# A change to a kernel

A Trainium2 kernel in Tile for eight cores. Each change is traced through the code before it is run; then its result is given, and at the end why.

## The inputs

From the reference program:

~~~python
kernel_name = 'mk_recurrent_d1_jaxref_r8_b316b1'
~~~

The reference program's inputs, by name, type and shape, before any split over the cores:

~~~text
L0_attn_u: bfloat16 [4, 256, 256]
L0_attn_W_in: bfloat16 [1156, 256]
L0_attn_W_conv: bfloat16 [640, 1, 4]
L0_attn_b_conv: bfloat16 [640]
L0_attn_dt_bias: bfloat16 [4]
L0_attn_A_log: bfloat16 [4]
L0_attn_D: bfloat16 [4]
L0_attn_norm_w: bfloat16 [512]
L0_attn_W_out: bfloat16 [256, 512]
L0_ffn_wg: bfloat16 [256, 8]
L0_ffn_fc1_w: bfloat16 [8, 256, 1024]
L0_ffn_fc1_b: bfloat16 [8, 1024]
L0_ffn_fc2_w: bfloat16 [8, 1024, 256]
L0_ffn_fc2_b: bfloat16 [8, 256]
~~~

## The kernel

This version passes the check below. Parts that the changes do not touch are left out, as marked.

~~~python
import concourse.bass as bass
import concourse.tile as tile
from concourse import mybir
from concourse.libnrt import PhysicalAddress, get_dma_mask_from_physical, logical_to_physical_core_id
BF = mybir.dt.bfloat16
F32 = mybir.dt.float32
ACT = mybir.ActivationFunctionType
ALU = mybir.AluOpType
AX = mybir.AxisListType
ET = mybir.EngineType
GROUPS = [list(range(8))]
COLS = ((0, 128), (128, 256))
def input_shard_spec():
    e8 = ("core_a", "core_b", "hbm")
    return {
        "L0_ffn_fc1_w": (e8, None, None),
        "L0_ffn_fc1_b": (e8, None),
        "L0_ffn_fc2_w": (e8, None, None),
        "L0_ffn_fc2_b": (e8, None),
        "L0_attn_dt_bias": ("hbm",),
        "L0_attn_A_log": ("hbm",),
        "L0_attn_D": ("hbm",),
        "L0_attn_norm_w": ("hbm",),
        "L0_attn_W_out": (None, "hbm"),
    }
def route(arm, r):
    chip = arm.logical - arm.logical % 8
    here = logical_to_physical_core_id(arm.logical, arm.node_id_4, trn_type="TRN2")
    there = logical_to_physical_core_id(chip + r, arm.node_id_4, trn_type="TRN2")
    pa = PhysicalAddress.from_phys(there, node_id=arm.node_id_4)
    return dict(pid=pa.pnc, routing_id=pa.rid, dma_engine_mask=get_dma_mask_from_physical(here, there))
def lanes(arm, src, dst):
    chip = arm.logical - arm.logical % 8
    a, b = (logical_to_physical_core_id(chip + r, arm.node_id_4, trn_type="TRN2") for r in (src, dst))
    return get_dma_mask_from_physical(a, b).bit_count()
def kernel(tc, ins, outs):
# ... lines 37 to 40 left out
    V, S, G, T = nc.vector, nc.scalar, nc.gpsimd, nc.tensor
    with tc.sbuf_pool(name="sb", bufs=1) as sb, tc.psum_pool(name="ps", bufs=1) as ps:
        def pst(tag, name, shape=(128, 512), dtype=F32):
            return ps.tile(list(shape), dtype, name=name, tag=tag, bufs={"t": 2, "l": 1, "g": 2, "m": 3}[tag])
        def sbt(name, shape, dtype=BF):
            return sb.tile(list(shape), dtype, name=name)
# ... lines 47 to 50 left out
        winz = sbt("winz", [128, 2, 256])
        wdt = sbt("wdt", [2, 256])
        wcv = sbt("wcv", [128, 5, 4])
        fc1 = sbt("fc1", [128, 2, 1024])
        fc2 = sbt("fc2", [128, 8, 256])
        wout = sbt("wout", [128, 2, 256])
        nwr = sbt("nwr", [2, 128])
        dpar = sbt("dpar", [128, 2])
        alog = sbt("alog", [128, 2])
        dtb = sbt("dtb", [128, 2])
        b1 = sbt("b1", [128, 8])
        b2 = sbt("b2", [128, 256])
        bcv = sbt("bcv", [1, 640])
        ident = sbt("ident", [128, 128])
        ustr = sbt("ustr", [128, 128])
        lstr = sbt("lstr", [128, 128])
        n256 = sbt("n256", [128, 128])
        maskn = sbt("maskn", [128, 128])
        iota = sbt("iota", [128, 256])
        uif = sbt("uif", [128, 128])
        zero = sbt("zero", [128, 512])
        ones = sbt("ones", [128, 256])
        mean_w = sbt("mean_w", [128, 128])
        epst = sbt("epst", [128, 1], F32)
# ... lines 75 to 79 left out
        bcx = sbt("bcx", [128, 384])
# ... lines 81 to 86 left out
        full = sbt("full", [128, 8, 256])
        def bc128(ap):
            return ap[:].unsqueeze(0).to_broadcast([128, 2])
        G.memset(b2[:], 0.0)
# ... lines 91 to 111 left out
        ENG = {ET.PE, ET.Activation, ET.DVE, ET.Pool}
        with tc.manual_schedule(engines=ENG):
# ... lines 114 to 126 left out
            V.memset(xpre[:, :, 0:4], 0.0)
            V.memset(bcx[:], 0.0)
            csb = sbt("csb", [128, 2, 128])
            V.memset(csb[:], 0.0)
            wgs = sbt("wgs", [128, 2, 3, 10])
            V.memset(wgs[:, :, 0, 9:10], 1.0)
            V.memset(wgs[:, :, 1:3, 9:10], 0.0)
            vpid = nc.vector.partition_id()
            notme = sbt("notme", [128, 8], F32)
            V.memset(notme[:], 1.0)
            V.tensor_copy(out=notme[:, bass.ds(vpid, 1)], in_=c01[:, 0:1])
            vb = vpid // 2
            ppid = nc.tensor.partition_id()
            pb = ppid // 2
            pp = ppid % 2
            def tri(out_, in_, step, cm, op, fill, n=128):
                G.affine_select(out=out_, in_=in_, pattern=[[step, n]], compare_op=op, fill=fill, base=0, channel_multiplier=cm)
            tri(ident[:], ones[:, 0:128], -1, 1, ALU.is_equal, 0.0)
            G.iota(iota[:], pattern=[[1, 256]], base=-256, channel_multiplier=0, allow_small_or_imprecise_dtypes=True)
            tri(ustr[:], ones[:, 0:128], 1, -1, ALU.is_gt, 0.0)
            tri(lstr[:], ones[:, 0:128], -1, 1, ALU.is_gt, 0.0)
            G.tensor_scalar(out=n256[:], in0=ident[:], scalar1=-256.0, scalar2=None, op0=ALU.mult)
            tri(uif[:], ones[:, 0:128], 1, -1, ALU.is_ge, 0.0)
            t2 = sbt("t2", [128, 2])
            G.tensor_tensor(out=t2[:], in0=ident[:, 0:2], in1=ident[:, 2:4], op=ALU.add)
            G.tensor_tensor(out=t2[:], in0=t2[:], in1=ident[:, 4:6], op=ALU.add)
            sel = sbt("sel", [128, 2, 128])
            G.tensor_copy(out=sel[:], in_=t2[:].unsqueeze(2).to_broadcast([128, 2, 128]))
            G.tensor_scalar(out=maskn[:], in0=lstr[:], scalar1=-1e30, scalar2=None, op0=ALU.mult)
            dz = pst("m", "dz")
            def dummy(n, w=512):
                for _ in range(n):
                    T.matmul(dz[:, 0:w], zero[:, 0:128], zero[:, 0:w], start=True, stop=True)
            dummy(2)
            st = sbt("st", [128, 8, 6], F32)
            xT = sbt("xT", [128, 2, 1024])
            lg_sb = sbt("lgs", [128, 8, 10], F32)
            def x_t(q, e):
                tp = pst("t" if q < 2 else "m", f"xtp{q}", (128, 2, 256), BF)
                for k in range(2):
                    for jj in range(2):
                        T.transpose(tp[:, k, jj * 128:(jj + 1) * 128], x[:, 2 * q + jj, k * 128:(k + 1) * 128], ident[:])
                if e is S:
                    S.copy(out=xT[:, :, q * 256:(q + 1) * 256], in_=tp[:])
                else:
                    V.tensor_copy(out=xT[:, :, q * 256:(q + 1) * 256], in_=tp[:])
            def stats(j):
                V.bn_stats(out=st[:, j, :], in_=x[:, j, :])
            x_t(0, S)
# ... lines 176 to 193 left out
            lg = pst("l", "lg", (128, 8, 30))
            def logits(q):
                for j in (2 * q, 2 * q + 1):
                    for k in range(2):
                        T.matmul(lg[:, j, :], xT[:, k, j * 128:(j + 1) * 128], wgs[:, k].rearrange("p t e -> p (t e)"),
                                 start=(k == 0), stop=(k == 1))
# ... lines 200 to 208 left out
            sj = sbt("sj", [128, 256])
            def square(j):
                S.activation(out=sj[:], in_=x[:, j, :], func=ACT.Square, accum_out=ss[:, j - 4:j - 3])
            for k in range(2):
                T.transpose(wbp[:, k, 256:384], winx[:, 2, k * 128:(k + 1) * 128], ident[:])
            wdr = sbt("wdr", [128, 2, 2], F32)
            wds = sbt("wds", [128, 2, 2, 2])
            wdmS = sbt("wdmS", [128, 2], F32)
            square(4)
            S.copy(out=wdT[:], in_=wbp[:, :, 384:386])
            square(5)
            for j in range(6, 8):
                square(j)
            dummy(4)
            V.tensor_reduce(out=lg_sb[:], in_=lg[:].rearrange("p n (t e) -> p n e t", t=3), axis=AX.X, op=ALU.add)
            gt = sbt("gt", [128, 8, 8])
            V.tensor_tensor(out=gt[:], in0=lg_sb[:, :, 0:8], in1=lg_sb[:, :, 8:9].to_broadcast([128, 8, 8]), op=ALU.is_gt)
            smv = lg_sb[:, 4:8, 9:10]
            V.tensor_scalar(out=st[:, 4:8, 1:2], in0=smv, scalar1=1.0 / 256.0, scalar2=None, op0=ALU.mult)
            mu = sbt("mu", [128, 8, 1], F32)
            df = sbt("df", [128, 8, 1], F32)
# ... lines 230 to 259 left out
            P = sbt("P", [128, 8, 256])
            def onehot(e, j):
                e.tensor_scalar(out=P[:, j, :], in0=iota[:], scalar1=posc[:, j:j + 1], scalar2=None, op0=ALU.is_equal)
            V.tensor_tensor(out=m2[:], in0=m2[:], in1=df[:], op=ALU.add)
            onehot(G, 7)
            onehot(V, 0)
            for k in range(2):
                for t in range(2):
                    T.transpose(wbp[:, k, t * 128:(t + 1) * 128], winx[:, t, k * 128:(k + 1) * 128], ident[:])
            dt_p = pst("m", "dt_p", (128, 2, 4))
            S.activation(out=lv[:], in_=m2[:, :, 0], func=ACT.Ln, scale=1.0 / 256.0, bias=epst[:])
            S.activation(out=rs[:], in_=lv[:], func=ACT.Exp, scale=-0.5)
            aug = sbt("aug", [128, 8, 6])
            S.copy(out=aug[:, :, 0], in_=rs[:])
            S.copy(out=winT[:, :, 256:640], in_=wbp[:, :, 0:384])
            wcx = sbt("wcx", [128, 3, 4])
            S.copy(out=wcx[:, 2, :], in_=wcv[:, 4, :])
            S.copy(out=wcx[:, 0:2, :], in_=wcv[:, bass.ds(apar * 2, 2), :])
            S.copy(out=bcx[0:1, 0:256], in_=bcv[:, bass.ds(apar * 256, 256)])
            S.copy(out=bcx[0:1, 256:384], in_=bcv[:, 512:640])
            aexp = sbt("aexp", [128, 2], F32)
            S.activation(out=aexp[:], in_=alog[:], func=ACT.Exp)
            dps = [pst("g", f"dp{i}", (128, 256)) for i in range(2)]
            PT = sbt("PT", [128, 2, 1024])
            def p_t(j, i):
                T.transpose(ptp[i][:, j * 128:(j + 1) * 128], P[:, j, i * 128:(i + 1) * 128], ident[:])
            def disp(j):
                for i in range(2):
                    T.matmul(dps[i][:], P[:, j, i * 128:(i + 1) * 128], x[:, j, :], start=(j == 0), stop=(j == 7))
            dv0, dv, da, de, du, dl, dd, dr, dq, dt = [sbt("sp%d" % i, [128, 4], F32) for i in range(10)]
            v22 = lambda t: t[:].rearrange("p (j h) -> p j h", j=2)
            m1 = sbt("m1", [128, 8], F32)
            qd = sbt("qd", [128, 8, 9], F32)
            onehot(V, 1)
            onehot(V, 2)
            V.tensor_tensor(out=mu[:], in0=st[:, :, 1:2], in1=st[:, :, 4:5], op=ALU.add)
            onehot(V, 3)
            onehot(V, 4)
            V.scalar_tensor_tensor(out=nmr[:], in0=mu[:, :, 0], scalar=-0.5, in1=rs[:], op0=ALU.mult, op1=ALU.mult)
            V.tensor_tensor(out=aug[:, :, 1], in0=rs[:], in1=aug[:, :, 0], op=ALU.subtract)
            V.tensor_copy(out=aug[:, :, 2], in_=nmr[:])
            V.tensor_tensor(out=aug[:, :, 3], in0=nmr[:], in1=aug[:, :, 2], op=ALU.subtract)
            onehot(V, 5)
            onehot(V, 6)
            for j in range(4):
                disp(j)
            for j in range(2):
                for k in range(2):
                    T.matmul(dt_p[:, j, :], xT[:, k, bass.ds(pb * 256 + j * 128, 128)], wds[:, k].rearrange("p t h -> p (t h)"),
                             start=(k == 0), stop=(k == 1))
            disp(4)
            disp(5)
            V.tensor_reduce(out=m1[:], in_=lg_sb[:, :, 0:8], axis=AX.X, op=ALU.max)
            V.tensor_reduce(out=v22(dv0), in_=dt_p[:].rearrange("p j (t h) -> p j h t", t=2), axis=AX.X, op=ALU.add)
            V.tensor_tensor(out=qd[:], in0=lg_sb[:, :, 0:9], in1=m1[:].unsqueeze(2).to_broadcast([128, 8, 9]), op=ALU.subtract)
            V.tensor_tensor(out=v22(dv), in0=v22(dv0), in1=rs[:, bass.ds(vb * 2, 2)].unsqueeze(2).to_broadcast([128, 2, 2]), op=ALU.mult)
            V.tensor_tensor(out=qd[:], in0=qd[:], in1=rs[:].unsqueeze(2).to_broadcast([128, 8, 9]), op=ALU.mult)
            V.tensor_tensor(out=v22(dv), in0=v22(dv), in1=dtb[:].unsqueeze(1).to_broadcast([128, 2, 2]), op=ALU.add)
            V.scalar_tensor_tensor(out=da[:], in0=dv[:], scalar=-1.0, in1=dv[:], op0=ALU.mult, op1=ALU.min)
            disp(6)
            sl_p = pst("l", "sl_p", (128, 2, 4))
            for i in range(2):
                for jj in range(8):
                    T.matmul(sl_p[:, i, :], P[:, jj, i * 128:(i + 1) * 128], aug[:, jj, 0:4], start=(jj == 0), stop=(jj == 7))
            disp(7)
            sl = sbt("sl", [128, 4], F32)
            ex = sbt("ex", [128, 8, 9], F32)
            S.activation(out=de[:], in_=da[:], func=ACT.Exp)
            dn = sbt("dn", [128, 2, 256])
            V.tensor_scalar(out=du[:], in0=de[:], scalar1=1.0, scalar2=None, op0=ALU.add)
            V.tensor_reduce(out=sl[:], in_=sl_p[:].rearrange("p i (a t) -> p (i a) t", t=2), axis=AX.X, op=ALU.add)
            V.tensor_scalar(out=dn[:, 0, :], in0=dps[0][:], scalar1=sl[:, 0:1], scalar2=sl[:, 1:2], op0=ALU.mult, op1=ALU.add)
            S.activation(out=ex[:], in_=qd[:], func=ACT.Exp)
            S.activation(out=dl[:], in_=du[:], func=ACT.Ln)
            S.activation(out=dn[:, 1, :], in_=dps[1][:], func=ACT.Identity, scale=sl[:, 2:3], bias=sl[:, 3:4])
            S.preload_act_table_set("gelu_apprx_tanh_and_others")
            ptp = [pst("t" if i == 0 else "l", f"ptp{i}", (128, 1024), BF) for i in range(2)]
            for i in range(2):
                for j in range(5):
                    p_t(j, i)
            dT = sbt("dT", [128, 2, 256])
            dtp = pst("t", "dtp", (128, 2, 256), BF)
            for i in range(2):
                for k in range(2):
                    T.transpose(dtp[:, k, i * 128:(i + 1) * 128], dn[:, i, k * 128:(k + 1) * 128], ident[:])
            wzp = pst("m", "wzp", (128, 2, 256), BF)
            for k in range(2):
                for t in range(2):
                    T.transpose(wzp[:, k, t * 128:(t + 1) * 128], winz[:, t, k * 128:(k + 1) * 128], ident[:])
            nw_p = pst("m", "nw_p", (128, 2), BF)
            T.transpose(nw_p[:], nwr[:], ident[0:2, 0:2])
            wop = pst("m", "wop", (128, 2, 256), BF)
            for c in range(2):
                for t in range(2):
                    T.transpose(wop[:, c, t * 128:(t + 1) * 128], wout[:, t, c * 128:(c + 1) * 128], ident[:])
            nwc = sbt("nwc", [128, 2], F32)
            b1f = sbt("b1f", [128, 8], F32)
            G.tensor_copy(out=b1f[:], in_=b1[:])
            diag = sbt("diag", [128, 12, 128])
            def mk_diag(t0, t1):
                n = (t1 - t0) * 4
                G.tensor_tensor(out=diag[:, t0 * 4:t1 * 4], in0=ident[:].unsqueeze(1).to_broadcast([128, n, 128]),
                                in1=wcx[:, t0:t1].rearrange("p t k -> p (t k)").unsqueeze(2).to_broadcast([128, n, 128]), op=ALU.mult)
            mk_diag(2, 3)
            oth = sbt("oth", [128, 8, 8], F32)
            om = sbt("om", [128, 8], F32)
            z8 = sbt("z8", [128, 8], F32)
            gs = sbt("gs", [128, 8], F32)
            ga = sbt("ga", [128, 8], F32)
            G.tensor_tensor(out=oth[:], in0=ex[:, :, 0:8], in1=notme[:].unsqueeze(1).to_broadcast([128, 8, 8]), op=ALU.mult)
            mk_diag(0, 2)
            xnm = sbt("xnm", [128, 2, 256])
            def own_norm(j):
                V.tensor_scalar(out=xnm[:, j, :], in0=x[:, bass.ds(vb * 2 + j, 1), :].rearrange("p a f -> p (a f)"),
                                scalar1=rs[:, bass.ds(vb * 2 + j, 1)], scalar2=nmr[:, bass.ds(vb * 2 + j, 1)],
                                op0=ALU.mult, op1=ALU.add)
            own_norm(0)
            V.tensor_copy(out=dT[:], in_=dtp[:])
            own_norm(1)
            V.tensor_scalar(out=nwc[:], in0=nw_p[:], scalar1=128.0 ** 0.5, scalar2=None, op0=ALU.mult)
            V.tensor_reduce(out=z8[:], in_=ex[:, :, 0:8], axis=AX.X, op=ALU.add)
            V.tensor_reduce(out=om[:], in_=oth[:], axis=AX.X, op=ALU.max)
            V.tensor_tensor(out=gs[:], in0=ex[:, :, 8], in1=om[:], op=ALU.add)
            V.scalar_tensor_tensor(out=gs[:], in0=z8[:], scalar=1e-9, in1=gs[:], op0=ALU.mult, op1=ALU.max)
            V.reciprocal(out=gs[:], in_=gs[:])
            V.tensor_tensor(out=ga[:], in0=ex[:, :, 8], in1=gs[:], op=ALU.mult)
            G.tensor_copy(out=aug[:, :, 4], in_=ga[:])
            G.tensor_tensor(out=aug[:, :, 5], in0=ga[:], in1=aug[:, :, 4], op=ALU.subtract)
            G.memset(full[:], 0.0)
            mtp = pst("m", "mtp", (128, 2, 2, 128), BF)
            zs = sbt("zs", [128, 2, 256])
            zt = sbt("zt", [128, 2, 256])
            xmT = sbt("xmT", [128, 2, 256])
            def mamba_t():
                for j in range(2):
                    for k in range(2):
                        T.transpose(mtp[:, k, j, :], xnm[:, j, k * 128:(k + 1) * 128], ident[:])
                V.tensor_copy(out=xmT[:], in_=mtp[:].rearrange("p k j l -> p k (j l)"))
            def softplus():
                V.tensor_scalar(out=dd[:], in0=du[:], scalar1=-1.0, scalar2=1e-30, op0=ALU.add, op1=ALU.add)
                V.tensor_copy(out=PT[:, 0, :], in_=ptp[0][:])
                V.reciprocal(out=dr[:], in_=dd[:])
                V.tensor_tensor(out=dr[:], in0=dr[:], in1=de[:], op=ALU.mult)
                V.tensor_copy(out=winT[:, :, 0:256], in_=wzp[:])
                V.scalar_tensor_tensor(out=dq[:], in0=dl[:], scalar=1e-30, in1=dr[:], op0=ALU.add, op1=ALU.mult)
                V.scalar_tensor_tensor(out=dt[:], in0=dv[:], scalar=0.0, in1=dq[:], op0=ALU.max, op1=ALU.add)
                V.scalar_tensor_tensor(out=adt[:], in0=v22(dt), scalar=-1.0,
                                       in1=aexp[:].unsqueeze(1).to_broadcast([128, 2, 2]), op0=ALU.mult, op1=ALU.mult)
            adt = sbt("adt", [128, 2, 2], F32)
            def proj(ts):
                xp = pst("m", f"xp{ts[0]}", (128, 2, 256))
                for i, t in enumerate(ts):
                    for k in range(2):
                        T.matmul(xp[:, i, :], winT[:, k, 256 + t * 128:384 + t * 128], xmT[:, k, :], start=(k == 0), stop=(k == 1))
                V.tensor_copy(out=xpre[:, ts[0]:ts[0] + len(ts), 4:260], in_=xp[:, 0:len(ts), :])
            xc = sbt("xc", [128, 2, 256])
            bc = sbt("bc", [64, 2, 256])
            th = sbt("th", [128, 4, 256])
            hT = sbt("hT", [128, 8, 256])
            def ffn1(mm):
                hp = pst("g", f"hp{mm}", (128, 2, 256))
                for i in range(2):
                    m = mm * 2 + i
                    for k in range(2):
                        T.matmul(hp[:, i, :], fc1[:, k, m:1024:8], dT[:, k, :], start=(k == 0), stop=(k == 1))
                for i in range(2):
                    m = mm * 2 + i
                    S.activation(out=hT[:, m, :], in_=hp[:, i, :], func=ACT.Gelu_apprx_tanh, bias=b1f[:, m:m + 1])
            woT = sbt("woT", [128, 2, 256])
            for c in range(2):
                S.activation(out=woT[:, c, :], in_=wop[:, c, :], func=ACT.Copy, scale=nwc[:, c:c + 1])
            ffn1(0)
            mamba_t()
            for i in range(2):
                for j in range(5, 8):
                    p_t(j, i)
            ffn1(1)
            softplus()
            ffn1(2)
            proj((2,))
            proj((0, 1))
            ffn1(3)
            ads = sbt("ads", [128, 2, 3, 2])
            ar = sbt("ar", [128, 2, 2], F32)
            G.tensor_copy(out=ads[:, :, 0, :], in_=adt[:])
            G.tensor_tensor(out=ar[:], in0=adt[:], in1=ads[:, :, 0, :], op=ALU.subtract)
            G.tensor_copy(out=ads[:, :, 1, :], in_=ar[:])
            G.tensor_tensor(out=ads[:, :, 2, :], in0=ar[:], in1=ads[:, :, 1, :], op=ALU.subtract)
            cown = sbt("cown", [128, 2, 2], F32)
            zp = pst("m", "zp", (128, 2, 256))
            for t in range(2):
                for k in range(2):
                    T.matmul(zp[:, t, :], winT[:, k, t * 128:(t + 1) * 128], xmT[:, k, :], start=(k == 0), stop=(k == 1))
            S.activation(out=zt[:], in_=zp[:], func=ACT.Tanh, scale=0.5)
            bcp = pst("m", "bcp", (128, 256))
            for k in range(4):
                T.matmul(bcp[:], diag[:, 8 + k, :], xpre[:, 2, 1 + k:257 + k], start=(k == 0), stop=False)
            T.matmul(bcp[:], bcx[:, 256:384], ones[:], start=False, stop=True)
            cc_p = pst("t", "cc_p", (128, 2, 3, 2))
            av = lambda j: ads[:, j].rearrange("p t h -> p (t h)")
            T.matmul(cc_p[:, 0].rearrange("p t h -> p (t h)"), uif[:], av(0), start=True, stop=True)
            T.matmul(cc_p[:, 1].rearrange("p t h -> p (t h)"), uif[:], av(1), start=True, stop=False)
            T.matmul(cc_p[:, 1].rearrange("p t h -> p (t h)"), ones[:, 0:128], av(0), start=False, stop=True)
            V.tensor_reduce(out=cown[:], in_=cc_p[:].rearrange("p j t h -> p j h t"), axis=AX.X, op=ALU.add)
            V.scalar_tensor_tensor(out=zs[:], in0=zt[:], scalar=1.0, in1=zp[:], op0=ALU.add, op1=ALU.mult)
            csv = csb[:, :, 0:6].rearrange("p j (t h) -> p j t h", t=3)
            cr1 = sbt("cr1", [128, 2, 2], F32)
            bias = sbt("bias", [128, 2, 2], F32)
            G.tensor_copy(out=csv[:, :, 0, :], in_=cown[:])
            G.tensor_tensor(out=cr1[:], in0=cown[:], in1=csv[:, :, 0, :], op=ALU.subtract)
            G.tensor_copy(out=csv[:, :, 1, :], in_=cr1[:])
            G.tensor_tensor(out=csv[:, :, 2, :], in0=cr1[:], in1=csv[:, :, 1, :], op=ALU.subtract)
            G.tensor_scalar(out=bias[:], in0=cown[:], scalar1=-1.0, scalar2=None, op0=ALU.mult)
            dph = sbt("dph", [128, 2], F32)
            G.tensor_scalar(out=dph[:], in0=dpar[:], scalar1=0.5, scalar2=None, op0=ALU.mult)
            dI = sbt("dI", [128, 2, 128])
            G.tensor_tensor(out=dI[:], in0=ident[:].unsqueeze(1).to_broadcast([128, 2, 128]),
                            in1=dph[:].unsqueeze(2).to_broadcast([128, 2, 128]), op=ALU.mult)
            cp = pst("m", "cp", (128, 2, 256))
            for t in range(2):
# ... lines 480 to 501 left out
            eo = sbt("eo", [128, 2, 256])
            def ffn2(i):
                ep = pst("g", f"ep{i}", (128, 256))
                T.matmul(ep[:], ones[:, 0:128], b2[:], start=True, stop=False)
                for m in range(8):
                    T.matmul(ep[:], hT[:, m, i * 128:(i + 1) * 128], fc2[:, m, :], start=False, stop=(m == 7))
                if i == 0:
                    V.tensor_scalar(out=eo[:, i, :], in0=ep[:], scalar1=gc[:, i:i + 1], scalar2=None, op0=ALU.mult)
                else:
                    S.activation(out=eo[:, i, :], in_=ep[:], func=ACT.Copy, scale=gc[:, i:i + 1])
            ffn2(0)
            g_p = pst("m", "g_p", (128, 384))
            T.matmul(g_p[:, 0:256], bc[:, 0, 0:128], bc[:, 1, :], start=True, stop=True)
            T.matmul(g_p[:, 256:384], bc[:, 0, 128:256], bc[:, 1, 128:256], start=True, stop=True)
            Gm = sbt("Gm", [128, 384])
            V.tensor_scalar(out=Gm[:], in0=g_p[:], scalar1=0.125, scalar2=None, op0=ALU.mult)
            E = sbt("E", [128, 2, 384])
            for h in range(2):
                dif = pst("m", f"dif{h}", (128, 384))
                T.matmul(dif[:, 0:256], sel[:, h, :], cT[:], start=True, stop=False)
                T.matmul(dif[:, 256:384], sel[:, h, :], cT[:, 128:256], start=False, stop=False)
                T.matmul(dif[:].rearrange("p (b l) -> p b l", b=3)[:, 0:3:2, :], ident[:],
                         maskn[:].unsqueeze(1).to_broadcast([128, 2, 128]), start=False, stop=True)
                S.activation(out=E[:, h, 0:256], in_=dif[:, 0:256], func=ACT.Exp, bias=bias[:, 0, h:h + 1])
                S.activation(out=E[:, h, 256:384], in_=dif[:, 256:384], func=ACT.Exp, bias=bias[:, 1, h:h + 1])
            xkp = pst("t", "xkp", (128, 4, 128), BF)
            for j in range(2):
                for h in range(2):
                    T.transpose(xkp[:, j * 2 + h, :], xc[:, h, j * 128:(j + 1) * 128], ident[:])
            xtk = sbt("xtk", [128, 4, 128])
            V.tensor_tensor(out=xtk[:], in0=xkp[:], in1=dt[:].unsqueeze(2).to_broadcast([128, 4, 128]), op=ALU.mult)
            ffn2(1)
            MT = sbt("MT", [128, 2, 384])
            for h in range(2):
                V.tensor_tensor(out=MT[:, h, :], in0=E[:, h, :], in1=Gm[:], op=ALU.mult)
            y_p = pst("m", "y_p", (128, 2, 256))
            for h in range(2):
                T.matmul(y_p[:, h, :], dI[:, h, :], xc[:, h, :], start=True, stop=False)
                T.matmul(y_p[:, h, :], xtk[:, h, :], MT[:, h, 0:256], start=False, stop=False)
                T.matmul(y_p[:, h, 128:256], xtk[:, 2 + h, :], MT[:, h, 256:384], start=False, stop=True)
            gT = sbt("gT", [128, 2, 256])
            V.tensor_tensor(out=gT[:], in0=y_p[:], in1=zs[:], op=ALU.mult)
            gsq = sbt("gsq", [128, 2, 256])
            so_p = pst("m", "so_p", (128, 256))
            mo_p = pst("t", "mo_p", (128, 1))
            V.tensor_tensor(out=gsq[:], in0=gT[:], in1=gT[:], op=ALU.mult)
            def scatter(q):
                c0, c1 = COLS[q]
                for a, b, tag, e in ((0, 4, "g", S), (4, 6, "g", S), (6, 8, "t", V)):
                    yp = pst(tag, f"yp{q}{a}", (128, b - a, c1 - c0))
                    for j in range(a, b):
                        for c in range(2):
                            T.matmul(yp[:, j - a, :], PT[:, c, j * 128:(j + 1) * 128], eo[:, c, c0:c1],
                                     start=(c == 0), stop=(c == 1))
                    if e is V:
                        V.tensor_copy(out=ysend[q][:, a:b, :], in_=yp[:])
                    else:
                        S.copy(out=ysend[q][:, a:b, :], in_=yp[:])
# ... lines 560 to 569 left out
        with tc.collective(replica_groups=GROUPS, shared_outs=[yrecv[0][:], yrecv[1][:], srecv[:]], sems=4, stream="a") as cc:
# ... lines 571 to 579 left out
            cc.wait_inc(yb, n, acquire=[yrecv[1][:]])
            cc.wait_inc(done, nc.gpsimd.remote_dma_broadcast_local_sem_inc, acquire_for_writing=[ysend[0][:]], block_collective=True)
        with tc.manual_schedule(engines=ENG):
            st_p = pst("m", "st_p", (128, 256))
# ... lines 584 to 600 left out
            for q in range(2):
# ... lines 602 to 606 left out
                S.activation(out=ft[:, c0:c1], in_=fy[:], func=ACT.Tanh, scale=0.5)
            def fa_(q):
                qs = slice(*COLS[q])
                V.scalar_tensor_tensor(out=fa[:, qs], in0=ft[:, qs], scalar=1.0, in1=fys[q][:], op0=ALU.add, op1=ALU.mult)
            def dlt_(q):
                qs = slice(*COLS[q])
                V.scalar_tensor_tensor(out=dlt[:, qs], in0=st_p[:, qs], scalar=rrs[:], in1=fa[:, qs], op0=ALU.mult, op1=ALU.mult)
            def fin_(q):
                qs = slice(*COLS[q])
                V.tensor_tensor(out=fin[:, qs], in0=dlt[:, qs], in1=xo[:, qs], op=ALU.add)
# ... lines 617 to 622 left out
        with tc.collective(replica_groups=GROUPS, shared_outs=[full[:]], sems=4, stream="b") as cc:
            for arm in tc.SwitchCoreId([ET.Pool]):
# ... lines 625 to 627 left out
                if me == 0:
                    for q in range(4):
                        cc.wait_inc(cc.sems[q], sum(lanes(arm, r, 0) for r in range(8)), acquire=[full[q * 32:q * 32 + 32]])
        outr = out[:].flatten_outer_dims().rearrange("(n p) d -> p n d", p=128)
        for q in range(4):
            nc.sync.dma_start(out=outr[q * 32:q * 32 + 32], in_=full[q * 32:q * 32 + 32])
~~~

## The check

Each version is built for the chip and then run in the instruction-level simulator with its race detector on. The run must end, and the outputs must be finite and agree with the reference within bounds. A version can fail by a data race, a semaphore race, a deadlock, NaN or inf, wrong values, a read of memory that it has not written, or a refusal by the build. The simulator fills memory that was never written with NaN and refuses most reads of bytes that still belong to an earlier tile. Tile gives a tile its slot at its first write; tiles of one tag take their slots in the order in which the code first writes them, while other ready work may be reordered; a deadlock over slots is found when the kernel is built.

## Change 1, to the kernel above

~~~diff
--- before.py
+++ after.py
@@ -63,9 +63,7 @@
         bcv = sbt("bcv", [1, 640])
         ident = sbt("ident", [128, 128])
         ustr = sbt("ustr", [128, 128])
-        lstr = sbt("lstr", [128, 128])
         n256 = sbt("n256", [128, 128])
-        maskn = sbt("maskn", [128, 128])
         iota = sbt("iota", [128, 256])
         uif = sbt("uif", [128, 128])
         zero = sbt("zero", [128, 512])
@@ -127,7 +125,9 @@
             V.memset(xpre[:, :, 0:4], 0.0)
             V.memset(bcx[:], 0.0)
             csb = sbt("csb", [128, 2, 128])
-            V.memset(csb[:], 0.0)
+            neg = sbt("neg", [128, 128])
+            V.memset(neg[:], -1e30)
+            V.memset(neg[0:6, :], 0.0)
             wgs = sbt("wgs", [128, 2, 3, 10])
             V.memset(wgs[:, :, 0, 9:10], 1.0)
             V.memset(wgs[:, :, 1:3, 9:10], 0.0)
@@ -136,6 +136,8 @@
             V.memset(notme[:], 1.0)
             V.tensor_copy(out=notme[:, bass.ds(vpid, 1)], in_=c01[:, 0:1])
             vb = vpid // 2
+            vpar = vpid % 2
+            ab = apid // 2
             ppid = nc.tensor.partition_id()
             pb = ppid // 2
             pp = ppid % 2
@@ -144,7 +146,6 @@
             tri(ident[:], ones[:, 0:128], -1, 1, ALU.is_equal, 0.0)
             G.iota(iota[:], pattern=[[1, 256]], base=-256, channel_multiplier=0, allow_small_or_imprecise_dtypes=True)
             tri(ustr[:], ones[:, 0:128], 1, -1, ALU.is_gt, 0.0)
-            tri(lstr[:], ones[:, 0:128], -1, 1, ALU.is_gt, 0.0)
             G.tensor_scalar(out=n256[:], in0=ident[:], scalar1=-256.0, scalar2=None, op0=ALU.mult)
             tri(uif[:], ones[:, 0:128], 1, -1, ALU.is_ge, 0.0)
             t2 = sbt("t2", [128, 2])
@@ -152,7 +153,13 @@
             G.tensor_tensor(out=t2[:], in0=t2[:], in1=ident[:, 4:6], op=ALU.add)
             sel = sbt("sel", [128, 2, 128])
             G.tensor_copy(out=sel[:], in_=t2[:].unsqueeze(2).to_broadcast([128, 2, 128]))
-            G.tensor_scalar(out=maskn[:], in0=lstr[:], scalar1=-1e30, scalar2=None, op0=ALU.mult)
+            selm = sbt("selm", [128, 2, 128])
+            G.affine_select(out=neg[:], in_=neg[:], pattern=[[1, 128]], compare_op=ALU.is_gt, fill=0.0, base=6, channel_multiplier=-1)
+            G.tensor_tensor(out=selm[:], in0=sel[:], in1=neg[:].unsqueeze(1).to_broadcast([128, 2, 128]), op=ALU.add)
+            mc = sbt("mc", [128, 2, 6])
+            G.memset(mc[:], -1e30)
+            G.affine_select(out=mc[:], in_=mc[:], pattern=[[0, 2], [-1, 6]], compare_op=ALU.is_gt, fill=0.0, base=-122, channel_multiplier=1)
+            G.tensor_copy(out=csb[:, :, 6:128], in_=ident[:, 0:122].unsqueeze(1).to_broadcast([128, 2, 122]))
             dz = pst("m", "dz")
             def dummy(n, w=512):
                 for _ in range(n):
@@ -215,10 +222,10 @@
             wds = sbt("wds", [128, 2, 2, 2])
             wdmS = sbt("wdmS", [128, 2], F32)
             square(4)
-            S.copy(out=wdT[:], in_=wbp[:, :, 384:386])
             square(5)
             for j in range(6, 8):
                 square(j)
+            S.copy(out=wdT[:], in_=wbp[:, :, 384:386])
             dummy(4)
             V.tensor_reduce(out=lg_sb[:], in_=lg[:].rearrange("p n (t e) -> p n e t", t=3), axis=AX.X, op=ALU.add)
             gt = sbt("gt", [128, 8, 8])
@@ -272,13 +279,6 @@
             aug = sbt("aug", [128, 8, 6])
             S.copy(out=aug[:, :, 0], in_=rs[:])
             S.copy(out=winT[:, :, 256:640], in_=wbp[:, :, 0:384])
-            wcx = sbt("wcx", [128, 3, 4])
-            S.copy(out=wcx[:, 2, :], in_=wcv[:, 4, :])
-            S.copy(out=wcx[:, 0:2, :], in_=wcv[:, bass.ds(apar * 2, 2), :])
-            S.copy(out=bcx[0:1, 0:256], in_=bcv[:, bass.ds(apar * 256, 256)])
-            S.copy(out=bcx[0:1, 256:384], in_=bcv[:, 512:640])
-            aexp = sbt("aexp", [128, 2], F32)
-            S.activation(out=aexp[:], in_=alog[:], func=ACT.Exp)
             dps = [pst("g", f"dp{i}", (128, 256)) for i in range(2)]
             PT = sbt("PT", [128, 2, 1024])
             def p_t(j, i):
@@ -299,6 +299,10 @@
             V.tensor_tensor(out=aug[:, :, 1], in0=rs[:], in1=aug[:, :, 0], op=ALU.subtract)
             V.tensor_copy(out=aug[:, :, 2], in_=nmr[:])
             V.tensor_tensor(out=aug[:, :, 3], in0=nmr[:], in1=aug[:, :, 2], op=ALU.subtract)
+            xnm = sbt("xnm", [128, 2, 256])
+            for j in range(2):
+                S.activation(out=xnm[:, j, :], in_=x[:, bass.ds(ab * 2 + j, 1), :].rearrange("p a f -> p (a f)"), func=ACT.Identity,
+                             scale=rs[:, bass.ds(ab * 2 + j, 1)], bias=nmr[:, bass.ds(ab * 2 + j, 1)])
             onehot(V, 5)
             onehot(V, 6)
             for j in range(4):
@@ -309,13 +313,20 @@
                              start=(k == 0), stop=(k == 1))
             disp(4)
             disp(5)
+            V.tensor_reduce(out=v22(dv0), in_=dt_p[:].rearrange("p j (t h) -> p j h t", t=2), axis=AX.X, op=ALU.add)
             V.tensor_reduce(out=m1[:], in_=lg_sb[:, :, 0:8], axis=AX.X, op=ALU.max)
-            V.tensor_reduce(out=v22(dv0), in_=dt_p[:].rearrange("p j (t h) -> p j h t", t=2), axis=AX.X, op=ALU.add)
+            V.tensor_tensor(out=v22(dv), in0=v22(dv0), in1=rs[:, bass.ds(vb * 2, 2)].unsqueeze(2).to_broadcast([128, 2, 2]), op=ALU.mult)
             V.tensor_tensor(out=qd[:], in0=lg_sb[:, :, 0:9], in1=m1[:].unsqueeze(2).to_broadcast([128, 8, 9]), op=ALU.subtract)
-            V.tensor_tensor(out=v22(dv), in0=v22(dv0), in1=rs[:, bass.ds(vb * 2, 2)].unsqueeze(2).to_broadcast([128, 2, 2]), op=ALU.mult)
-            V.tensor_tensor(out=qd[:], in0=qd[:], in1=rs[:].unsqueeze(2).to_broadcast([128, 8, 9]), op=ALU.mult)
             V.tensor_tensor(out=v22(dv), in0=v22(dv), in1=dtb[:].unsqueeze(1).to_broadcast([128, 2, 2]), op=ALU.add)
             V.scalar_tensor_tensor(out=da[:], in0=dv[:], scalar=-1.0, in1=dv[:], op0=ALU.mult, op1=ALU.min)
+            V.tensor_tensor(out=qd[:], in0=qd[:], in1=rs[:].unsqueeze(2).to_broadcast([128, 8, 9]), op=ALU.mult)
+            S.activation(out=de[:], in_=da[:], func=ACT.Exp)
+            V.tensor_scalar(out=du[:], in0=de[:], scalar1=1.0, scalar2=None, op0=ALU.add)
+            wcx = sbt("wcx", [128, 3, 4])
+            S.copy(out=wcx[:, 2, :], in_=wcv[:, 4, :])
+            S.copy(out=wcx[:, 0:2, :], in_=wcv[:, bass.ds(apar * 2, 2), :])
+            aexp = sbt("aexp", [128, 2], F32)
+            S.activation(out=aexp[:], in_=alog[:], func=ACT.Exp)
             disp(6)
             sl_p = pst("l", "sl_p", (128, 2, 4))
             for i in range(2):
@@ -324,34 +335,35 @@
             disp(7)
             sl = sbt("sl", [128, 4], F32)
             ex = sbt("ex", [128, 8, 9], F32)
-            S.activation(out=de[:], in_=da[:], func=ACT.Exp)
             dn = sbt("dn", [128, 2, 256])
-            V.tensor_scalar(out=du[:], in0=de[:], scalar1=1.0, scalar2=None, op0=ALU.add)
+            S.activation(out=ex[:], in_=qd[:], func=ACT.Exp)
+            S.activation(out=dl[:], in_=du[:], func=ACT.Ln)
             V.tensor_reduce(out=sl[:], in_=sl_p[:].rearrange("p i (a t) -> p (i a) t", t=2), axis=AX.X, op=ALU.add)
             V.tensor_scalar(out=dn[:, 0, :], in0=dps[0][:], scalar1=sl[:, 0:1], scalar2=sl[:, 1:2], op0=ALU.mult, op1=ALU.add)
-            S.activation(out=ex[:], in_=qd[:], func=ACT.Exp)
-            S.activation(out=dl[:], in_=du[:], func=ACT.Ln)
             S.activation(out=dn[:, 1, :], in_=dps[1][:], func=ACT.Identity, scale=sl[:, 2:3], bias=sl[:, 3:4])
             S.preload_act_table_set("gelu_apprx_tanh_and_others")
-            ptp = [pst("t" if i == 0 else "l", f"ptp{i}", (128, 1024), BF) for i in range(2)]
-            for i in range(2):
-                for j in range(5):
-                    p_t(j, i)
+            mtp = pst("m", "mtp", (128, 2, 2, 128), BF)
+            zs = sbt("zs", [128, 2, 256])
+            zt = sbt("zt", [128, 2, 256])
+            xmT = sbt("xmT", [128, 2, 256])
+            for j in range(2):
+                for k in range(2):
+                    T.transpose(mtp[:, k, j, :], xnm[:, j, k * 128:(k + 1) * 128], ident[:])
+            V.tensor_copy(out=xmT[:], in_=mtp[:].rearrange("p k j l -> p k (j l)"))
+            wop = pst("t", "wop", (128, 2, 256), BF)
+            wzp = pst("m", "wzp", (128, 2, 256), BF)
+            for k in range(2):
+                for t in range(2):
+                    T.transpose(wzp[:, k, t * 128:(t + 1) * 128], winz[:, t, k * 128:(k + 1) * 128], ident[:])
+            for c in range(2):
+                for t in range(2):
+                    T.transpose(wop[:, c, t * 128:(t + 1) * 128], wout[:, t, c * 128:(c + 1) * 128], ident[:])
             dT = sbt("dT", [128, 2, 256])
             dtp = pst("t", "dtp", (128, 2, 256), BF)
             for i in range(2):
                 for k in range(2):
                     T.transpose(dtp[:, k, i * 128:(i + 1) * 128], dn[:, i, k * 128:(k + 1) * 128], ident[:])
-            wzp = pst("m", "wzp", (128, 2, 256), BF)
-            for k in range(2):
-                for t in range(2):
-                    T.transpose(wzp[:, k, t * 128:(t + 1) * 128], winz[:, t, k * 128:(k + 1) * 128], ident[:])
-            nw_p = pst("m", "nw_p", (128, 2), BF)
-            T.transpose(nw_p[:], nwr[:], ident[0:2, 0:2])
-            wop = pst("m", "wop", (128, 2, 256), BF)
-            for c in range(2):
-                for t in range(2):
-                    T.transpose(wop[:, c, t * 128:(t + 1) * 128], wout[:, t, c * 128:(c + 1) * 128], ident[:])
+            V.tensor_copy(out=dT[:], in_=dtp[:])
             nwc = sbt("nwc", [128, 2], F32)
             b1f = sbt("b1f", [128, 8], F32)
             G.tensor_copy(out=b1f[:], in_=b1[:])
@@ -368,43 +380,6 @@
             ga = sbt("ga", [128, 8], F32)
             G.tensor_tensor(out=oth[:], in0=ex[:, :, 0:8], in1=notme[:].unsqueeze(1).to_broadcast([128, 8, 8]), op=ALU.mult)
             mk_diag(0, 2)
-            xnm = sbt("xnm", [128, 2, 256])
-            def own_norm(j):
-                V.tensor_scalar(out=xnm[:, j, :], in0=x[:, bass.ds(vb * 2 + j, 1), :].rearrange("p a f -> p (a f)"),
-                                scalar1=rs[:, bass.ds(vb * 2 + j, 1)], scalar2=nmr[:, bass.ds(vb * 2 + j, 1)],
-                                op0=ALU.mult, op1=ALU.add)
-            own_norm(0)
-            V.tensor_copy(out=dT[:], in_=dtp[:])
-            own_norm(1)
-            V.tensor_scalar(out=nwc[:], in0=nw_p[:], scalar1=128.0 ** 0.5, scalar2=None, op0=ALU.mult)
-            V.tensor_reduce(out=z8[:], in_=ex[:, :, 0:8], axis=AX.X, op=ALU.add)
-            V.tensor_reduce(out=om[:], in_=oth[:], axis=AX.X, op=ALU.max)
-            V.tensor_tensor(out=gs[:], in0=ex[:, :, 8], in1=om[:], op=ALU.add)
-            V.scalar_tensor_tensor(out=gs[:], in0=z8[:], scalar=1e-9, in1=gs[:], op0=ALU.mult, op1=ALU.max)
-            V.reciprocal(out=gs[:], in_=gs[:])
-            V.tensor_tensor(out=ga[:], in0=ex[:, :, 8], in1=gs[:], op=ALU.mult)
-            G.tensor_copy(out=aug[:, :, 4], in_=ga[:])
-            G.tensor_tensor(out=aug[:, :, 5], in0=ga[:], in1=aug[:, :, 4], op=ALU.subtract)
-            G.memset(full[:], 0.0)
-            mtp = pst("m", "mtp", (128, 2, 2, 128), BF)
-            zs = sbt("zs", [128, 2, 256])
-            zt = sbt("zt", [128, 2, 256])
-            xmT = sbt("xmT", [128, 2, 256])
-            def mamba_t():
-                for j in range(2):
-                    for k in range(2):
-                        T.transpose(mtp[:, k, j, :], xnm[:, j, k * 128:(k + 1) * 128], ident[:])
-                V.tensor_copy(out=xmT[:], in_=mtp[:].rearrange("p k j l -> p k (j l)"))
-            def softplus():
-                V.tensor_scalar(out=dd[:], in0=du[:], scalar1=-1.0, scalar2=1e-30, op0=ALU.add, op1=ALU.add)
-                V.tensor_copy(out=PT[:, 0, :], in_=ptp[0][:])
-                V.reciprocal(out=dr[:], in_=dd[:])
-                V.tensor_tensor(out=dr[:], in0=dr[:], in1=de[:], op=ALU.mult)
-                V.tensor_copy(out=winT[:, :, 0:256], in_=wzp[:])
-                V.scalar_tensor_tensor(out=dq[:], in0=dl[:], scalar=1e-30, in1=dr[:], op0=ALU.add, op1=ALU.mult)
-                V.scalar_tensor_tensor(out=dt[:], in0=dv[:], scalar=0.0, in1=dq[:], op0=ALU.max, op1=ALU.add)
-                V.scalar_tensor_tensor(out=adt[:], in0=v22(dt), scalar=-1.0,
-                                       in1=aexp[:].unsqueeze(1).to_broadcast([128, 2, 2]), op0=ALU.mult, op1=ALU.mult)
             adt = sbt("adt", [128, 2, 2], F32)
             def proj(ts):
                 xp = pst("m", f"xp{ts[0]}", (128, 2, 256))
@@ -426,19 +401,45 @@
                     m = mm * 2 + i
                     S.activation(out=hT[:, m, :], in_=hp[:, i, :], func=ACT.Gelu_apprx_tanh, bias=b1f[:, m:m + 1])
             woT = sbt("woT", [128, 2, 256])
-            for c in range(2):
+            def wo_scale(c):
                 S.activation(out=woT[:, c, :], in_=wop[:, c, :], func=ACT.Copy, scale=nwc[:, c:c + 1])
+            proj((2,))
+            V.tensor_copy(out=winT[:, :, 0:256], in_=wzp[:])
+            proj((0, 1))
+            nw_p = pst("m", "nw_p", (128, 2), BF)
+            T.transpose(nw_p[:], nwr[:], ident[0:2, 0:2])
+            V.tensor_scalar(out=nwc[:], in0=nw_p[:], scalar1=128.0 ** 0.5, scalar2=None, op0=ALU.mult)
+            V.tensor_scalar(out=dd[:], in0=du[:], scalar1=-1.0, scalar2=1e-30, op0=ALU.add, op1=ALU.add)
+            V.tensor_reduce(out=z8[:], in_=ex[:, :, 0:8], axis=AX.X, op=ALU.add)
+            V.reciprocal(out=dr[:], in_=dd[:])
+            V.tensor_reduce(out=om[:], in_=oth[:], axis=AX.X, op=ALU.max)
+            V.tensor_tensor(out=dr[:], in0=dr[:], in1=de[:], op=ALU.mult)
+            V.tensor_tensor(out=gs[:], in0=ex[:, :, 8], in1=om[:], op=ALU.add)
+            V.scalar_tensor_tensor(out=dq[:], in0=dl[:], scalar=1e-30, in1=dr[:], op0=ALU.add, op1=ALU.mult)
+            V.scalar_tensor_tensor(out=gs[:], in0=z8[:], scalar=1e-9, in1=gs[:], op0=ALU.mult, op1=ALU.max)
+            V.scalar_tensor_tensor(out=dt[:], in0=dv[:], scalar=0.0, in1=dq[:], op0=ALU.max, op1=ALU.add)
+            V.reciprocal(out=gs[:], in_=gs[:])
+            V.scalar_tensor_tensor(out=adt[:], in0=v22(dt), scalar=-1.0,
+                                   in1=aexp[:].unsqueeze(1).to_broadcast([128, 2, 2]), op0=ALU.mult, op1=ALU.mult)
+            V.tensor_tensor(out=ga[:], in0=ex[:, :, 8], in1=gs[:], op=ALU.mult)
+            V.tensor_copy(out=bcx[0:1, 0:256], in_=bcv[:, bass.ds(vpar * 256, 256)])
+            V.tensor_copy(out=bcx[0:1, 256:384], in_=bcv[:, 512:640])
+            ptp = [pst("t" if i == 0 else "l", f"ptp{i}", (128, 1024), BF) for i in range(2)]
             ffn1(0)
-            mamba_t()
-            for i in range(2):
-                for j in range(5, 8):
-                    p_t(j, i)
+            wo_scale(0)
             ffn1(1)
-            softplus()
+            zp = pst("m", "zp", (128, 2, 256))
+            for t in range(2):
+                for k in range(2):
+                    T.matmul(zp[:, t, :], winT[:, k, t * 128:(t + 1) * 128], xmT[:, k, :], start=(k == 0), stop=(k == 1))
+            wo_scale(1)
             ffn1(2)
-            proj((2,))
-            proj((0, 1))
+            for j in range(8):
+                p_t(j, 1)
             ffn1(3)
+            for j in range(8):
+                p_t(j, 0)
+            V.tensor_copy(out=PT[:, 0, :], in_=ptp[0][:])
             ads = sbt("ads", [128, 2, 3, 2])
             ar = sbt("ar", [128, 2, 2], F32)
             G.tensor_copy(out=ads[:, :, 0, :], in_=adt[:])
@@ -446,10 +447,6 @@
             G.tensor_copy(out=ads[:, :, 1, :], in_=ar[:])
             G.tensor_tensor(out=ads[:, :, 2, :], in0=ar[:], in1=ads[:, :, 1, :], op=ALU.subtract)
             cown = sbt("cown", [128, 2, 2], F32)
-            zp = pst("m", "zp", (128, 2, 256))
-            for t in range(2):
-                for k in range(2):
-                    T.matmul(zp[:, t, :], winT[:, k, t * 128:(t + 1) * 128], xmT[:, k, :], start=(k == 0), stop=(k == 1))
             S.activation(out=zt[:], in_=zp[:], func=ACT.Tanh, scale=0.5)
             bcp = pst("m", "bcp", (128, 256))
             for k in range(4):
@@ -470,6 +467,8 @@
             G.tensor_copy(out=csv[:, :, 1, :], in_=cr1[:])
             G.tensor_tensor(out=csv[:, :, 2, :], in0=cr1[:], in1=csv[:, :, 1, :], op=ALU.subtract)
             G.tensor_scalar(out=bias[:], in0=cown[:], scalar1=-1.0, scalar2=None, op0=ALU.mult)
+            G.tensor_copy(out=aug[:, :, 4], in_=ga[:])
+            G.tensor_tensor(out=aug[:, :, 5], in0=ga[:], in1=aug[:, :, 4], op=ALU.subtract)
             dph = sbt("dph", [128, 2], F32)
             G.tensor_scalar(out=dph[:], in0=dpar[:], scalar1=0.5, scalar2=None, op0=ALU.mult)
             dI = sbt("dI", [128, 2, 128])
@@ -518,10 +517,10 @@
             E = sbt("E", [128, 2, 384])
             for h in range(2):
                 dif = pst("m", f"dif{h}", (128, 384))
-                T.matmul(dif[:, 0:256], sel[:, h, :], cT[:], start=True, stop=False)
-                T.matmul(dif[:, 256:384], sel[:, h, :], cT[:, 128:256], start=False, stop=False)
-                T.matmul(dif[:].rearrange("p (b l) -> p b l", b=3)[:, 0:3:2, :], ident[:],
-                         maskn[:].unsqueeze(1).to_broadcast([128, 2, 128]), start=False, stop=True)
+                T.matmul(dif[:, 0:128], selm[:, h, :], cT[:, 0:128], start=True, stop=False)
+                T.matmul(dif[:, 128:256], sel[:, h, :], cT[:, 128:256], start=False, stop=False)
+                T.matmul(dif[:, 256:384], selm[:, h, :], cT[:, 128:256], start=False, stop=False)
+                T.matmul(dif[:].rearrange("p (b l) -> p b l", b=3)[:, 0:3:2, 122:128], ident[:], mc[:], start=False, stop=True)
                 S.activation(out=E[:, h, 0:256], in_=dif[:, 0:256], func=ACT.Exp, bias=bias[:, 0, h:h + 1])
                 S.activation(out=E[:, h, 256:384], in_=dif[:, 256:384], func=ACT.Exp, bias=bias[:, 1, h:h + 1])
             xkp = pst("t", "xkp", (128, 4, 128), BF)
@@ -541,6 +540,7 @@
                 T.matmul(y_p[:, h, 128:256], xtk[:, 2 + h, :], MT[:, h, 256:384], start=False, stop=True)
             gT = sbt("gT", [128, 2, 256])
             V.tensor_tensor(out=gT[:], in0=y_p[:], in1=zs[:], op=ALU.mult)
+            G.memset(full[:], 0.0)
             gsq = sbt("gsq", [128, 2, 256])
             so_p = pst("m", "so_p", (128, 256))
             mo_p = pst("t", "mo_p", (128, 1))
~~~

### Trace

1. Hunks, in order.
 - `lstr` and `maskn` are dropped.
 - `csb`'s zero memset goes; `neg` is added and set by VectorE.
 - `vpar` and `ab` are added.
 - `selm` and `mc` are added, and `csb[:, :, 6:128]` is filled by GpSimd.
 - `wdT` copy moves behind the squares.
 - `wcx` and `aexp` move later; the `bcx` row copies move to VectorE.
 - `xnm` moves to ScalarE.
 - `dv`/`qd`/`de`/`du` are reordered.
 - PSUM tiles are reordered: `mtp`, `wzp`, `xp2`, `xp0`, `nw_p`, `zp` on "m"; `wop` moves to "t" ahead of `dtp`; `ptp` comes after.
 - Softplus is inlined and interleaved with the gate work; `wo_scale` is interleaved with `ffn1`.
 - `aug` columns 4 and 5 and the `full` memset move later.
 - The `dif` matmuls are rebuilt.

2. Mask values. Does the new form equal `maskn`? The old `lstr[p, l]` is 1 for p > l, so `maskn` is -1e30 there. In the new form `neg` starts at -1e30, with rows 0 to 5 zero. The select keeps it where 6 + m - k > 0. For row k = 6 + i that is m > i. `csb[:, j, 6 + i]` holds column i of the identity, so row 6 + i of `cT` holds 1 at l = i, given that `cT` is the block-wise transpose of `csb` (the transposing lines are left out; the use of `sel` over 128 rows against `cT[:]` fits that). The product at [m, l] gains `neg[6 + l, m]`, which is -1e30 for m > l. First trip l = 0: rows m = 1..127 are masked. Middle l = 60: m = 61..127. Last l = 121: m = 122..127. It agrees.

3. Columns 122 to 127 have no identity row, since 6 + 122 = 128. `mc` keeps -1e30 where -122 + p - c > 0, so p > 122 + c. For c = 0 that is p = 123..127; for c = 5 none. This is the old triangle again. The output view `[:, 0:3:2, 122:128]` has shape [128, 2, 6], as `mc` has.

4. Do the identity rows spoil the unmasked block? `sel` has rows from `t2`, which is 1 only at p = h, h + 2, h + 4, all below 6. Rows 6 and up are 0, so `dif[:, 128:256]` receives 0 × 1. In `selm` each column l meets one nonzero extra row; the others give -1e30 × 0 = 0. All are finite in bf16, and `Exp` of about -1e30 gives 0.

5. PSUM bits of `dif`: `start=True` on columns 0:128 clears the bank's bits. The next two writes, to 128:256 and 256:384, find clear bits and overwrite. The `mc` write finds set bits in columns 122:128 and 378:384 and adds. The Trainium skill's PSUM page describes exactly this idiom, one first matmul and disjoint columns.

6. Is all of `csb` written before it is transposed? Columns 0:6 come from `csv` t = 0, 1, 2, each two heads; columns 6:128 from GpSimd's copy of `ident[:, 0:122]`. Together 128 columns, for both j. `neg` is fully set by `V.memset` before GpSimd reads it; `mc` by `G.memset`. Tile tracks these tiles across engines. The gap closes.

7. `xnm` on ScalarE reads `rs`, `nmr` and `x`. `nmr` is written by VectorE's `scalar_tensor_tensor` above in the text. `Identity` computes x × `rs` + `nmr`, the same affine as before. `ab` needs `apid`, whose definition would lie in the left-out lines that also define `apar`; nothing printed decides it.

8. Could ScalarE and VectorE wait on each other? VectorE reaches `nmr` after `onehot` 0..4, needing only `rs`, which ScalarE has issued. ScalarE then does `xnm`, then `de`, which waits for `da`; VectorE issues `da` before `du`, which waits for `de`. `ex` and `dl` follow `qd` and `du`. `dn[:, 1]` waits for `sl`, behind `sl_p`, whose TensorE inputs are `P` and `aug` 0:4, all earlier. No cycle.

9. Tag "m", three slots, taken after `dt_p`: `mtp` A, `wzp` B, `xp2` C, `xp0` A, `nw_p` C, `zp` B, `bcp` A, `cp` C. `xp0` needs the `xmT` copy; `nw_p` needs the `xp2` copy, which VectorE issues before the `xp0` copy; `zp` needs the `winT` copy. VectorE's order is `xmT`, `dT`, `xp2`, `winT`, `xp0`, `nwc`, and TensorE's is `mtp`, `wzp`, `wop`, `dtp`, `xp2`, `xp0`, `nw_p`. Each release precedes its successor. `bcp` takes A, freed by the `xp0` copy; `cp` takes C, freed by `nwc`.

10. Tag "t", two slots: `wop`, `dtp`, `ptp0`, `cc_p`. Can `ptp0` block? Its slot may wait for `wo_scale(1)` on ScalarE. That sits behind the gelus of `ffn1(1)`, and TensorE writes `ptp0` only after `ffn1(3)`. `wo_scale` needs `nwc`, already produced before `ffn1(0)`. `cc_p` uses the slot freed by the `dT` copy. Tag "l": `ptp1` follows `sl_p`, freed by the `sl` reduction; its copy into `PT[:, 1]` lies in left-out lines after all its writes. Tag "g" passes from `dp0`, `dp1` to `hp0..3` as before.

11. GpSimd: `mk_diag` reads `wcx`, now written by ScalarE after `de` but earlier in the text; `oth` needs `ex`. VectorE's `om` needs `oth`, and GpSimd's `ads` needs `adt`, later on VectorE. No loop. `aug` 4:6 still comes before the left-out lines ahead of `ffn2`, so `gc` can be formed from them.

12. `bcx`: VectorE's memset precedes its row copies, and `bcp` reads `bcx` afterwards. `vpar` is a VectorE register used on VectorE, legal. `aexp` is written before `adt` reads it. `winT[:, :, 0:256]` is written before `zp`, and `xmT` before `proj`.

13. `full` is cleared later but still before the stream "b" collective that shares it, so the zeros cannot follow arriving data. SBUF changes by about 280 bytes a partition: 512 freed, 792 added.

14. Forecast. No fault appears in the printed lines. The riskiest new access is the identity rows carried in `csb` through `cT`, closed by the `csb[:, :, 6:128]` copy together with the `mc` matmul that completes the last six columns. What remains uncertain is names in left-out lines, such as `apid`.

Verdict before the run: it passes the check (chance of passing: 86 in 100).

### Result

The version passed the check.

## Why change 1 passed

A near version produced NaN or inf:

~~~text
concourse.bass_interp.WorkerFailure: Worker process crashed during simulation: 1 (exit code 1), 2 (exit code 1), 3 (exit code 1), 4 (exit code 1), 5 (exit code 1), 6 (exit code 1), 7 (exit code 1), 8 (exit code 1)
Worker 1 raised bass_rust.NonfiniteError: dt.float32@dif0_648_set:[[384, 128], [1, 256]]_acted has 4370 nonfinite elements, 13.336181640625%
(The other workers' errors are in this exception's `raised`, and on stderr.)
~~~

From that version to this one (the hunks that bear on the fault; one other is left out):

~~~diff
--- before.py
+++ after.py
@@ -127,5 +126,7 @@
             V.memset(bcx[:], 0.0)
             csb = sbt("csb", [128, 2, 128])
-            V.memset(csb[:], 0.0)
+            neg = sbt("neg", [128, 128])
+            V.memset(neg[:], -1e30)
+            V.memset(neg[0:6, :], 0.0)
             wgs = sbt("wgs", [128, 2, 3, 10])
             V.memset(wgs[:, :, 0, 9:10], 1.0)
@@ -153,7 +154,11 @@
             sel = sbt("sel", [128, 2, 128])
             G.tensor_copy(out=sel[:], in_=t2[:].unsqueeze(2).to_broadcast([128, 2, 128]))
-            G.tensor_scalar(out=msk[:, 0:128], in0=uif[:], scalar1=0.125, scalar2=None, op0=ALU.mult)
-            G.memset(msk[:, 128:256], 0.125)
-            G.tensor_copy(out=msk[:, 256:384], in_=msk[:, 0:128])
+            selm = sbt("selm", [128, 2, 128])
+            G.affine_select(out=neg[:], in_=neg[:], pattern=[[1, 128]], compare_op=ALU.is_gt, fill=0.0, base=6, channel_multiplier=-1)
+            G.tensor_tensor(out=selm[:], in0=sel[:], in1=neg[:].unsqueeze(1).to_broadcast([128, 2, 128]), op=ALU.add)
+            mc = sbt("mc", [128, 2, 6])
+            G.memset(mc[:], -1e30)
+            G.affine_select(out=mc[:], in_=mc[:], pattern=[[0, 2], [-1, 6]], compare_op=ALU.is_gt, fill=0.0, base=-122, channel_multiplier=1)
+            G.tensor_copy(out=csb[:, :, 6:128], in_=ident[:, 0:122].unsqueeze(1).to_broadcast([128, 2, 122]))
             dz = pst("m", "dz")
             def dummy(n, w=512):
@@ -509,10 +514,12 @@
             T.matmul(g_p[:, 256:384], bc[:, 0, 128:256], bc[:, 1, 128:256], start=True, stop=True)
             Gm = sbt("Gm", [128, 384])
-            V.tensor_tensor(out=Gm[:], in0=g_p[:], in1=msk[:], op=ALU.mult)
+            V.tensor_scalar(out=Gm[:], in0=g_p[:], scalar1=0.125, scalar2=None, op0=ALU.mult)
             E = sbt("E", [128, 2, 384])
             for h in range(2):
                 dif = pst("m", f"dif{h}", (128, 384))
-                T.matmul(dif[:, 0:256], sel[:, h, :], cT[:], start=True, stop=True)
-                T.matmul(dif[:, 256:384], sel[:, h, :], cT[:, 128:256], start=True, stop=True)
+                T.matmul(dif[:, 0:128], selm[:, h, :], cT[:, 0:128], start=True, stop=False)
+                T.matmul(dif[:, 128:256], sel[:, h, :], cT[:, 128:256], start=False, stop=False)
+                T.matmul(dif[:, 256:384], selm[:, h, :], cT[:, 128:256], start=False, stop=False)
+                T.matmul(dif[:].rearrange("p (b l) -> p b l", b=3)[:, 0:3:2, 122:128], ident[:], mc[:], start=False, stop=True)
                 S.activation(out=E[:, h, 0:256], in_=dif[:, 0:256], func=ACT.Exp, bias=bias[:, 0, h:h + 1])
                 S.activation(out=E[:, h, 256:384], in_=dif[:, 256:384], func=ACT.Exp, bias=bias[:, 1, h:h + 1])
@@ -526,5 +533,5 @@
             MT = sbt("MT", [128, 2, 384])
             for h in range(2):
-                V.scalar_tensor_tensor(out=MT[:, h, :], in0=E[:, h, :], scalar=1.0, in1=Gm[:], op0=ALU.min, op1=ALU.mult)
+                V.tensor_tensor(out=MT[:, h, :], in0=E[:, h, :], in1=Gm[:], op=ALU.mult)
             y_p = pst("m", "y_p", (128, 2, 256))
             for h in range(2):
~~~

The change rebuilds the causal mask that must reach `dif` before `Exp`. The near version adds no mask there: `sel` against `cT` fills all of `dif`, `Exp` runs on it, and only afterwards `op0=ALU.min` with 1.0 and `msk` through `Gm` bring the masked entries to zero. The message names `dif0`, columns 0:256, after the activation, with 4370 nonfinite elements: 4370 of 128 × 256 = 32768 is 13.336 percent. The seat is m > l in the first block, 8128 positions, where the exponent can grow large and positive: in columns 0:256 the new mask changes only these entries, and with them masked the run passes. The check counts inf on the way, so a later `min` does not help.

This version puts -1e30 into the sum inside PSUM. `neg` row 6 + i keeps -1e30 for m > i, `csb[:, :, 6:128]` gives `cT` its identity rows (the transposing lines are left out), and `mc` adds the triangle of columns 122:128. `Exp` then gives 0, finite. `sel` is 0 from row 6 up, so the unmasked block is untouched.

The sum lands because one `start=True` clears the bank's bits, the next two matmuls overwrite disjoint columns and the `mc` matmul adds; that rule is the Trainium skill's PSUM page. Whether `min` would cap the near version's inf on a chip is not shown here.

The trace in hindsight. The forecast was right. Steps 2, 3 and 5 decided it: the mask matches the old triangle and reaches `dif` before `Exp`. Step 4: "each column l meets one nonzero extra row" is false for l = 122 to 127, which meet none; 122 columns, 0 to 121, meet one. Step 8: "needing only `rs`" is false: the `nmr` line also reads `mu`, written earlier on VectorE. The conclusion of step 9, that each release precedes its successor, and the 280 bytes in step 13 hold. In step 10 the slot that `ptp0` or `cc_p` takes is an assumption; either choice is freed in time. Steps 2, 7 and 10 lean on left-out lines: how `cT` is made, where `apid` is defined, the copy into `PT[:, 1]`. The pass settles these for the simulator.

To carry over. When a causal mask is moved into or out of an `Exp` argument, check that every masked entry is already large and negative in the accumulator before the activation, since a later clamp or multiply leaves inf on the way. Recount which rows and columns the new mask covers, the remainder included.
